# A change to a kernel

A Trainium2 kernel in Tile. Each change is traced through the code before it is run; then its result is given, and at the end why.

## The inputs

From the reference program:

~~~python
kernel_name = 'mk_adj_preln_d4_adj_128_3893f7'
~~~

The reference program's inputs, by name, type and shape:

~~~text
x: float32 [2708, 128]
adj: float32 [2708, 2708]
L1_gnn_msg_w: float32 [128, 256]
L1_gnn_msg_b: float32 [128]
L1_gnn_upd_w: float32 [128, 256]
L1_gnn_upd_b: float32 [128]
L1_gnn_ln_w: float32 [128]
L1_gnn_ln_b: float32 [128]
L2_gnn_W_msg: float32 [128, 128]
L2_gnn_b_msg: float32 [128]
L2_gnn_W_ih: float32 [384, 128]
L2_gnn_W_hh: float32 [384, 128]
L2_gnn_b_ih: float32 [384]
L2_gnn_b_hh: float32 [384]
L3_gnn_ff0_w: float32 [2, 128, 128]
L3_gnn_ff1_w: float32 [2, 128, 128]
L3_gnn_attn_w: float32 [2, 256]
L3_gnn_g1: float32 [128]
L3_gnn_b1: float32 [128]
L3_gnn_g2: float32 [128]
L3_gnn_b2: float32 [128]
~~~

## The kernel

This version passes the check below. Parts that the changes do not touch are left out, as marked.

~~~python
from contextlib import ExitStack
import concourse.bass as bass
import concourse.tile as tile
from concourse import mybir
from concourse._compat import with_exitstack
from concourse.masks import make_identity
F32 = mybir.dt.float32
BF16 = mybir.dt.bfloat16
AF = mybir.ActivationFunctionType
ALU = mybir.AluOpType
AX = mybir.AxisListType
U16 = mybir.dt.uint16
I32 = mybir.dt.int32
U8 = mybir.dt.uint8
PSUM = bass.MemoryType.PSUM
P = 128
N = 2708
D = 128
NT = (N + P - 1) // P
FULL = N // P
TAIL = N - FULL * P
CH = 512
CHUNKS = [(c, min(CH, N - c)) for c in range(0, N, CH)]
# ... lines 24 to 28 left out
NB = (N + JB - 1) // JB
S = 8
E = P
GROUPS = [(t, min(4, NT - t)) for t in range(0, NT, 4)]
# ... lines 33 to 38 left out
def listed_layers(ctx: ExitStack, tc: tile.TileContext, x, adj, w, out, flag):
    nc = tc.nc
    const = ctx.enter_context(tc.tile_pool(name="const", bufs=1))
    small = ctx.enter_context(tc.tile_pool(name="small", bufs=3))
    dram = ctx.enter_context(tc.tile_pool(name="dram", bufs=1, space=bass.MemoryType.DRAM))
    wdram = ctx.enter_context(tc.tile_pool(name="wdram", bufs=2, space=bass.MemoryType.DRAM))
    ps = ctx.enter_context(tc.tile_pool(name="ps", bufs=2, space=PSUM))
    def bank(name):
        return ps.tile([P, CH], F32, tag="ps", name=name)
    xs = const.tile([P, NT, D], F32, name="xs")
    h = const.tile([P, NT, D], F32, name="hs")
    adjT = dram.tile([P, NT, N], F32, name="adjT")
# ... lines 51 to 59 stand in the diff
    def load(pool, name, shape=None):
        t = pool.tile(list(shape or w[name].shape), F32, name=name)
        nc.sync.dma_start(t, w[name])
        return t
    def load_columns(pool, name):
        k = w[name].shape[0] // P
        t = pool.tile([P, k], F32, name=name)
        nc.sync.dma_start(t, w[name].rearrange("(k p) -> p k", p=P), allow_slow_non_contiguous=True)
        return t
    def load_rows(pool, name):
# ... lines 70 to 100 left out
    def turn(dst, p, rows, k, first=0, copy=None):
        for q in range(k):
            m = size(first + q)
            nc.tensor.transpose(p[:, q * P : q * P + m], rows(q)[0:m, :], ident[0:m, 0:m])
        n = span(first, k)[1]
        (copy or nc.vector.tensor_copy)(dst, p[:, 0:n])
    late = ctx.enter_context(tc.tile_pool(name="late", bufs=1))
    lists = ExitStack()
    keep = lists.enter_context(tc.tile_pool(name="keep", bufs=1))
    val = keep.tile([P, NT, NB, S], F32, name="val")
    col = keep.tile([P, NT, NB, S], U16, name="col")
    own = keep.tile([P, NT], F32, name="own")
    total = keep.tile([P, len(GROUPS) + 1, len(GROUPS)], F32, name="total")
    nc.gpsimd.memset(total, 0.0)
    nc.gpsimd.memset(own, 0.0)
    inv = keep.tile([P, NT], F32, name="inv_deg")
# ... lines 117 to 119 left out
    C = 4 * S + R + 1
    count = keep.tile([P, P], F32, name="count")
    nc.gpsimd.iota(count, [[1, P]], base=0, channel_multiplier=0, allow_small_or_imprecise_dtypes=True)
    count_h = keep.tile([P, P], BF16, name="count_h")
    nc.gpsimd.tensor_copy(count_h, count)
    ident_h = keep.tile([P, P], BF16, name="ident_h")
    nc.gpsimd.tensor_copy(ident_h, ident)
    part = keep.tile([P, 1], F32, name="part")
    nc.gpsimd.iota(part, [[0, 1]], base=0, channel_multiplier=1, allow_small_or_imprecise_dtypes=True)
    before = keep.tile([P, P], BF16, name="before")
    nc.gpsimd.tensor_scalar(before, count, part, None, ALU.is_gt)
# ... lines 131 to 137 stand in the diff
    for q in range(2):
        nc.gpsimd.tensor_copy(xb[q][:, :, 4 * S : 4 * S + R], part.unsqueeze(1).to_broadcast([P, NB, R]))
    LATER = NT - 3
    AT_ONCE = 3
    WIDE = 4
    def near_blocks(n):
        return range(n * P // JB, (n * P + size(n) - 1) // JB + 1)
    late_blocks = [(n, b) for n in range(LATER, NT - 1) for b in range(NB) if b not in near_blocks(n)]
    nc.gpsimd.memset(val[:, NT - 1, :, :], 0.0)
    nc.gpsimd.memset(col[:, NT - 1, :, :], 0.0)
    hT = keep.tile([D, N], F32, name="hT1")
    fix = lists.enter_context(tc.tile_pool(name="l1c", bufs=1))
# ... lines 150 to 158 left out
    def turn_rows(g):
        t, k = GROUPS[g]
        c, n = span(t, k)
        turn(hT[:, c : c + n], bank("p_h1"), lambda q: h[:, t + q, :], k, t, nc.scalar.copy)
    def blocks_of(g):
        return 4 * g, min(4, NB - 4 * g)
    def destinations(g):
        b0, bn = blocks_of(g)
        p = bank("p_d")
        pv = p.rearrange("p (b d) -> p b d", b=4)
        for b in range(b0, b0 + bn):
            k = width(b)
            nc.tensor.matmul(pv[0:k, b - b0, :], hT[:, b * JB : b * JB + k], msg_wT[:, 1, :], start=True, stop=True)
        whole = bn if width(b0 + bn - 1) == JB else bn - 1
        state["d", g] = [
            (pv[0:k, q0:q1, :], [d3[0:k, b0 + q0 : b0 + q1, q, :] for q in range(3)], q0, q1, k)
            for q0, q1, k in ((0, whole, JB), (whole, bn, width(NB - 1)))
            if q1 > q0
        ]
        for src, dst, q0, q1, k in state["d", g]:
            nc.scalar.copy(dst[0], src)
    def split_destinations(g):
        rest = d_rest
        for src, dst, q0, q1, k in state.pop(("d", g)):
            r = rest[0:k, q0:q1, :]
            nc.vector.tensor_tensor(r, src, dst[0], ALU.subtract)
            nc.scalar.copy(dst[1], r)
            nc.gpsimd.tensor_tensor(dst[2], r, dst[1], ALU.subtract)
    def sum_rows(t, k):
        for q in range(t, t + k):
            junk = pool.tile([P, D], F32, name="junk")
            nc.scalar.activation(junk, xs[:, q, :], AF.Copy, accum_out=flat[:, 0, q : q + 1])
        v = flat[:, 0, t : t + k]
        nc.gpsimd.tensor_scalar(v, v, -1.0 / D, None, ALU.mult)
    def sum_squares(t, k):
        for q in range(t, t + k):
            junk = pool.tile([P, D], F32, name="junk")
            nc.scalar.activation(
                junk, xs[:, q, :], AF.Square, bias=flat[:, 0, q : q + 1], accum_out=flat[:, 1, q : q + 1]
            )
        shift, ve, rstd, tmp = (flat[:, q, t : t + k] for q in range(4))
        nc.gpsimd.tensor_scalar(ve, ve, 1.0 / D, EPS, ALU.mult, ALU.add)
        nc.gpsimd.tensor_tensor(rstd, ve, minus_half[:, 0:k], ALU.pow)
        nc.gpsimd.tensor_tensor(tmp, rstd, rstd, ALU.mult)
        nc.gpsimd.tensor_tensor(tmp, tmp, ve, ALU.mult)
        nc.gpsimd.tensor_scalar(tmp, tmp, -0.5, 1.5, ALU.mult, ALU.add)
        nc.gpsimd.tensor_tensor(rstd, rstd, tmp, ALU.mult)
        nc.gpsimd.tensor_tensor(shift, shift, rstd, ALU.mult)
    def normal_rows(dst, t, k):
        scale_rows(
            [dst[:, q, 0:D] for q in range(t, t + k)], tiles_of(xs, t, k),
            flat[:, 2, t : t + k], flat[:, 0, t : t + k], AF.Relu,
        )
    RING = 4
    WINDOW = CH + 16 * (len(GROUPS) - 2)
    l0, ending = ExitStack(), ExitStack()
    ordered = ExitStack()
    lastp = ending.enter_context(tc.tile_pool(name="l0z", bufs=1, side="right"))
# ... lines 217 to 225 stand in the diff
    LAST = len(GROUPS) - 1
    last_sums = lastp.tile([P, 2, D + 1], F32, name="sums5")
    cuts, accs, nears = {}, {}, {}
    def window(c):
        return 4 * JB * c, min(CH * (c + 1), N)
    def load_cut(c, s):
        g0, gk = GROUPS[s]
        lo, hi = window(c)
        if c < LAST:
            a = rows_a.tile([P, 4, WINDOW], F32, name="a")
        else:
            a = lastp.tile([P, gk, hi - lo], F32, name=f"z{s}")
        cuts[c, s] = a
        if gk == 4 and (c, s) != (0, 0):
            nc.sync.dma_start(
                a[:, :, 0 : hi - lo], adj[g0 * P : (g0 + 4) * P, lo:hi].rearrange("(t p) e -> p t e", p=P)
            )
            return
        for n in range(g0, g0 + gk):
            m = size(n)
            nc.sync.dma_start(a[0:m, n - g0, 0 : hi - lo], adj[n * P : n * P + m, lo:hi])
    def mask_near(c, s):
        g0, gk = GROUPS[s]
        lo = window(c)[0]
        a = cuts[c, s]
        for n in range(g0, g0 + gk):
            m = size(n)
            for b in near_blocks(n):
                if b // 4 != c:
                    continue
                e, k = b * JB, width(b)
                e0, e1 = max(n * P, e), min(n * P + m, e + k)
                p = lastp if c == LAST else marked
                v = nears[n, b] = p.tile([P, JB], F32, name=f"near{n}_{b}" if c == LAST else "near")
                nc.gpsimd.tensor_copy(v[0:m, 0:k], a[0:m, n - g0, e - lo : e - lo + k])
                nc.gpsimd.tensor_tensor(
                    v[0:m, e0 - e : e1 - e], a[0:m, n - g0, e0 - lo : e1 - lo],
                    offdiag[0:m, e0 - n * P : e1 - n * P], ALU.mult,
                )
    def list_cut(c, s, n):
        m = size(n)
        lo = window(c)[0]
        units = []
        for b in range(4 * c, min(4 * c + 4, NB)):
            if b in near_blocks(n):
                units.append((b, nears.pop((n, b))[0:m, 0 : width(b)]))
            elif n < LATER:
                units.insert(0, (b, cuts[c, s][0:m, n - GROUPS[s][0], b * JB - lo : b * JB - lo + width(b)]))
        for k in range(0, len(units), 2):
            for b, v in units[k : k + 2]:
                nc.vector.max(val[0:m, n, b, :], v)
            for b, v in units[k : k + 2]:
                nc.vector.max_index(col[0:m, n, b, :], val[0:m, n, b, :], v)
    def work_cut(c, s):
        g0, gk = GROUPS[s]
        t0, tk = GROUPS[c]
        i0, iw = span(g0, gk)
# ... lines 283 to 296 stand in the diff
        js = list(range(t0, t0 + tk))
        turns = [js[q : q + 2] for q in range(0, tk, 2)] if gk < 4 == tk else [[j] for j in js]
        for js in turns:
            p = turnp.tile([P, CH], F32, name="p_T")
            k, n = size(js[0]), len(js)
            for i, j in enumerate(js):
                for q in range(gk):
                    m, e = size(g0 + q), j * P - lo
                    nc.tensor.transpose(
                        p[0:k, i * iw + q * P : i * iw + q * P + m], a[0:m, q, e : e + k], ident[0:m, 0:m]
                    )
            aT = turned.tile([P, CH], F32, name="aT")
            nc.scalar.copy(aT[0:k, 0 : n * iw], p[0:k, 0 : n * iw])
# ... lines 310 to 312 left out
            if c > 0 and todo and gk == 4:
# ... lines 314 to 316 left out
        e0, e1 = t0 * P - lo, t0 * P - lo + span(t0, tk)[1]
        whole = gk if gk == 4 else gk - 1
        sign = pool.tile([P, 4, CH], BF16, name="sign")
        nc.scalar.activation(
            sign[:, 0:whole, 0 : e1 - e0], a[:, 0:whole, e0:e1], AF.Sign, accum_out=total[:, s, c : c + 1]
        )
        if whole < gk:
            nc.scalar.activation(
                sign[0:TAIL, whole, 0 : e1 - e0], a[0:TAIL, whole, e0:e1], AF.Sign,
                accum_out=total[0:TAIL, s + 1, c : c + 1],
            )
        if c == s:
# ... lines 329 to 335 stand in the diff
                )
# ... lines 337 to 354 stand in the diff
        for q in range(k):
            nc.scalar.activation(part_x[:, q, :], sums_of(g, q), AF.Identity, scale=inv[:, t + q : t + q + 1])
        nc.gpsimd.tensor_tensor(xs[:, t : t + k, :], xs[:, t : t + k, :], part_x[:, 0:k, :], ALU.add)
    def enter(g):
        t, k = GROUPS[g]
        invert(g)
        for q in range(k):
            m = size(t + q)
            nc.vector.scalar_tensor_tensor(
                xs[0:m, t + q, :], sums_of(g, q)[0:m, :], inv[0:m, t + q : t + q + 1], xs[0:m, t + q, :],
                op0=ALU.mult, op1=ALU.add,
            )
        state["m", g] = moments(tiles_of(xs, t, k), "n1")
    def rows(g):
# ... lines 369 to 376 stand in the diff
        load_cut(0, s)
    nc.vector.tensor_scalar(offdiag, ident, -1.0, 1.0, ALU.mult, ALU.add)
    nc.gpsimd.memset(last_sums, 1.0)
    nc.gpsimd.memset(h0[:, :, D], 1.0)
    state["m", -1] = moments(tiles_of(xs, 0, 4), "n0")
# ... lines 382 to 390 stand in the diff
                [h0[:, q, 0:D] for q in range(4)], tiles_of(xs, 0, 4), *factors(*state.pop(("m", -1))), AF.Relu
# ... lines 392 to 405 stand in the diff
                ((normal_rows, 5),),
# ... lines 407 to 428 stand in the diff
            for v, name in ((upd_b, "upd_b"), (ln_w, "ln_w"), (ln_b, "ln_b"), (msg_b, "msg_b")):
                nc.sync.dma_start(v, w[name].partition_broadcast(P))
        if (c, s) == (2, 3):
            W_msgT, W_ihT, W_hhT = load(late, "W_msgT"), load(late, "W_ihT"), load(late, "W_hhT")
            b_msg, b_ih, b_hh = load_columns(late, "b_msg"), load_columns(late, "b_ih"), load_columns(late, "b_hh")
            ff0T, ff0, ff1T = load(late, "ff0T"), load(late, "ff0"), load(late, "ff1T")
            attn = load_columns(late, "attn")
            gain1, shift1, gain2, shift2 = (load_columns(late, v) for v in ("g1", "b1", "g2", "b2"))
# ... lines 437 to 450 stand in the diff
    gate_b = late.tile([P, 2], F32, name="gate_b")
    half_b = late.tile([P, 1], F32, name="half_b")
    NX = 2 * D + 4
    w_x = late.tile([P, NX], F32, name="w_x")
    def late_weights():
        nc.vector.tensor_tensor(gate_b, b_ih[:, 0:2], b_hh[:, 0:2], ALU.add)
        nc.vector.tensor_scalar(gate_b, gate_b, 0.5, None, ALU.mult)
        nc.vector.tensor_scalar(half_b, b_hh[:, 2:3], 0.5, None, ALU.mult)
        nc.vector.tensor_copy(w_x[:, 0 : 2 * D], ff0T)
# ... lines 460 to 464 left out
    with (
        tc.tile_pool(name="l1i", bufs=2, reuse_waits="tile") as work,
        tc.tile_pool(name="l1w", bufs=1, reuse_waits="tile") as once,
        tc.tile_pool(name="l1s", bufs=4, reuse_waits="tile") as selpool,
        tc.tile_pool(name="l1b", bufs=3, reuse_waits="tile") as three,
        tc.tile_pool(name="l1y", bufs=2, space=PSUM, reuse_waits="tile") as ypool,
        tc.tile_pool(name="l1m", bufs=2, space=PSUM, reuse_waits="tile") as mpool,
        tc.tile_pool(name="l1p", bufs=1, space=PSUM, reuse_waits="tile") as acc,
        tc.tile_pool(name="l1r", bufs=1, space=PSUM, reuse_waits="tile") as rpool,
    ):
        def split(dst, src, rest):
            nc.scalar.copy(dst[0], src)
            nc.vector.tensor_tensor(rest, src, dst[0], ALU.subtract)
            nc.scalar.copy(dst[1], rest)
            nc.gpsimd.tensor_tensor(dst[2], rest, dst[1], ALU.subtract)
        def count_rows(t):
            some = work.tile([P, NB, S], BF16, name="some")
            nc.vector.tensor_scalar(some, val[:, t, :, :], 0.0, None, ALU.is_gt)
            with nc.allow_low_precision("counts up to 8"):
                nc.vector.reduce_sum(rows_n[:, t, :], some, AX.X)
# ... lines 485 to 502 left out
        def list_late(t):
            units = state.pop(("late", t), [])
            for n, b, a in units:
                nc.vector.max(val[0 : size(n), n, b, :], a)
            for n, b, a in units:
                nc.vector.max_index(col[0 : size(n), n, b, :], val[0 : size(n), n, b, :], a)
        WIDE_AT = (len(late_blocks) + AT_ONCE - 1) // AT_ONCE + 1
        pieces = [(b, min(WIDE, NB - 1 - b)) for b in range(0, NB - 1, WIDE)]
        def load_wide():
            cols = state["wide"] = work.tile([P, WIDE, JB], F32, name="cols_a")
            for i, (b, k) in enumerate(pieces):
                nc.sync.dma_start(
                    cols[i * TAIL : (i + 1) * TAIL, 0:k, :],
                    adj[FULL * P : N, b * JB : (b + k) * JB].rearrange("r (b e) -> r b e", e=JB),
                )
        def list_wide():
            cols = state.pop("wide")
            tops = once.tile([P, WIDE, S], F32, name="tops")
            tops_at = once.tile([P, WIDE, S], U16, name="tops_at")
# ... lines 522 to 526 left out
            for i, (b, k) in enumerate(pieces):
                for dst, src in ((val, tops), (col, tops_at)):
# ... lines 529 to 531 left out
        def rank(t):
            p = rpool.tile([P, CH], F32, tag="r", name="p_r")
            nc.tensor.matmul(p[:, 0:NB], before, rows_n[:, t, :], start=True, stop=True)
            nc.vector.tensor_copy(ends[:, t, :], p[:, 0:NB])
            nc.vector.tensor_copy(ends4, p[:, 0:NB].unsqueeze(2).to_broadcast([P, NB, R]))
        def describe(t):
            x = xb[t % 2]
            rest = once.tile([P, NB, S], F32, name="v_r")
            split([x[:, :, q * S : (q + 1) * S] for q in range(3)], val[:, t, :, :], rest)
            nc.gpsimd.tensor_copy(x[:, :, 3 * S : 4 * S], col[:, t, :, :])
            nc.gpsimd.tensor_copy(x[:, :, C - 1], ends[:, t, :])
        def select_rows(t):
# ... lines 544 to 548 left out
        def finish_rows(t):
            sel = state[t]["sel"]
            nc.vector.tensor_tensor(sel, sel, later, ALU.subtract)
        def fetch(t, half):
# ... lines 553 to 560 left out
            nc.scalar.copy(
                st["lead"][:, half * HB : (half + 1) * HB, 0 : R + 1], y[:, :, 4 * S : C]
            )
            if half == 0:
                nc.scalar.copy(st["line"], y[:, 0:HP, 4 * S])
            st["ys"].append(y)
        def place(t):
# ... lines 568 to 571 left out
            hot = once.tile([P, NB, S], F32, name="hot")
            nc.vector.tensor_tensor(
                hot,
                count[:, 0:S].unsqueeze(1).to_broadcast([P, NB, S]),
                slot.unsqueeze(2).to_broadcast([P, NB, S]),
                ALU.is_equal,
            )
            picked = once.tile([P, NB, 4, S], F32, name="picked")
            for half, y in enumerate(st.pop("ys")):
                bs = slice(half * HB, (half + 1) * HB)
                nc.vector.tensor_tensor(
                    picked[:, bs, :, :],
                    y[:, :, 0 : 4 * S].rearrange("p b (q s) -> p b q s", s=S),
                    hot[:, bs, :].unsqueeze(2).to_broadcast([P, HB, 4, S]),
# ... lines 586 to 589 left out
            with nc.allow_low_precision("column numbers"):
                nc.vector.tensor_reduce(where[:, 0:NB], picked[:, :, 3, :], AX.X, ALU.max)
            nc.vector.reduce_sum(value, picked[:, :, 0:3, :], AX.XY)
# ... lines 593 to 610 left out
        def pass_on(t):
            st = state[t]
            p = rpool.tile([P, 2 * CH], BF16, tag="r", name="p_w")
            nc.tensor.transpose(p[:, 0:E], st.pop("where"), ident_h)
            turned = work.tile([NB, E], BF16, name="where_T")
            nc.scalar.copy(turned, p[0:NB, 0:E])
            passed = wdram.tile([NB, E], BF16, name="passed")
            nc.sync.dma_start(passed, turned)
            st["spread"] = once.tile([P, NB, E], BF16, name="spread")
            nc.sync.dma_start(
                st["spread"].rearrange("p b e -> p (b e)"), passed.rearrange("b e -> (b e)").partition_broadcast(P)
            )
        def columns(t):
            st = state[t]
            st["cols"] = work.tile([P, NB, E], BF16, name="cols")
            nc.vector.tensor_scalar(st["cols"], st.pop("spread"), part, None, ALU.is_equal)
# ... lines 627 to 635 left out
        def sources(k):
            if k not in projected:
                project(k)
            pv = projected.pop(k).rearrange("p (t c d) -> p t c d", t=2, c=2)
# ... lines 640 to 644 left out
            if m == P:
                bv = msg_b.unsqueeze(1).unsqueeze(1).to_broadcast([P, 2, 2, D])
                nc.vector.tensor_tensor(sb, pv, bv, ALU.add)
            else:
                for q in range(2):
                    mq = size(2 * k + q)
                    nc.vector.tensor_tensor(sb[0:mq, q, :, :], pv[0:mq, q, :, :], bv[0:mq, :, :], ALU.add)
# ... lines 652 to 692 left out
        def close_tile(t):
# ... lines 694 to 698 left out
            first, k = GROUPS[g]
            if t == first + k - 1:
                p = aggs[g]
                aggs[g] = once.tile([D, 4, P], F32, name="aggT")
                if m < P:
                    nc.scalar.copy(aggs[g][:, 0 : k - 1, :], p[:, 0 : k - 1, :])
                    nc.scalar.copy(aggs[g][:, k - 1, 0:m], p[:, k - 1, 0:m])
                else:
                    nc.scalar.copy(aggs[g][:, 0:k, :], p[:, 0:k, :])
        STEPS = 8
        ups, mixed = {}, {}
        def mix(g):
            t, k = GROUPS[g]
# ... lines 712 to 718 left out
        def update(g, step):
            t, k = GROUPS[g]
            if step == 0:
# ... lines 722 to 726 left out
                pv = mixed.pop(g).rearrange("p (t d) -> p t d", t=4)
                bv = upd_b.unsqueeze(1).to_broadcast([P, 4, D])
                whole = k if size(t + k - 1) == P else k - 1
                nc.vector.tensor_tensor(u[:, 0:whole, :], pv[:, 0:whole, :], bv[:, 0:whole, :], ALU.add)
                if whole < k:
                    nc.vector.tensor_tensor(u[0:TAIL, whole, :], pv[0:TAIL, whole, :], upd_b[0:TAIL, :], ALU.add)
                ups[g] = [u]
            u = ups[g][0]
            rows = tiles_of(u, 0, k)
            if step == 1:
                nc.scalar.activation(u[:, 0:k, :], u[:, 0:k, :], AF.Gelu)
            if step == 2:
                nc.vector.tensor_tensor(u[:, 0:k, :], u[:, 0:k, :], h[:, t : t + k, :], ALU.add)
                ups[g].append(moments(rows, "n1u"))
            if step in (3, 6):
                ups[g].append(factors(*ups[g].pop()))
            if step == 4:
                scale_rows(rows, rows, *ups[g].pop(), AF.Identity)
                for v, op in ((ln_w, ALU.mult), (ln_b, ALU.add)):
                    nc.gpsimd.tensor_tensor(u[:, 0:k, :], u[:, 0:k, :], v.unsqueeze(1).to_broadcast([P, k, D]), op)
            if step == 5:
                nc.vector.tensor_tensor(xs[:, t : t + k, :], xs[:, t : t + k, :], u[:, 0:k, :], ALU.add)
                ups[g].append(moments(tiles_of(xs, t, k), "n2"))
            if step == 7:
                scale_rows(tiles_of(h, t, k), tiles_of(xs, t, k), *ups[g].pop(), AF.Relu)
                ups.pop(g)
        def updates(t):
            for g, (first, k) in enumerate(GROUPS):
# ... lines 755 to 758 left out
        def period(t, between=()):
# ... lines 760 to 763 left out
            for k in range(GB):
# ... lines 765 to 768 left out
                if k == 0 and c:
                    pass_on(t + 1)
                if k == 1 and a:
                    rank(t + 3)
                if k == 1 and last:
                    gather(t - 1, GB - 2)
                elif k in (3, 5) and now:
# ... lines 776 to 781 left out
                elif k in (3, 5) and now:
                    gather(t, k - 2)
                if k == 1:
                    if now and t % 2 == 0 and t + 2 < NT:
                        project(t // 2 + 1)
                    for g, (first, n) in enumerate(GROUPS):
# ... lines 788 to 791 left out
                if k == 1 and a:
                    describe(t + 3)
                if k == 2:
                    if now and t % 2 == 0 and t + 2 < NT:
                        sources(t // 2 + 1)
                    if a:
                        select_rows(t + 3)
                    if now and t + 4 < NT:
                        count_rows(t + 4)
# ... lines 801 to 803 left out
                if k == 3 and c:
                    columns(t + 1)
                if k == 3 and b:
                    place(t + 2)
                if k == 4 and a:
                    finish_rows(t + 3)
                if k == 4:
                    load_late(t + 1)
                    if t + 1 == WIDE_AT:
                        load_wide()
                if k == GB - 1:
                    list_late(t)
                    if t == WIDE_AT:
                        list_wide()
        def fetch_both(t):
            for half in range(2):
                fetch(t, half)
# ... lines 821 to 844 stand in the diff
        for step, n in ((put_values, 0), (put_rest, 0), (finish_rows, 2)):
            step(n)
        if True:
            period(0)
            for t in range(1, NT + 1):
                period(t)
            for t in range(NT + 1, NT + 1 + STEPS):
                updates(t)
        ordered.close()
        puts.close()
        SETS = len(GROUPS) + 1
        lost = fix.tile([P, 4, NT], F32, name="lost1")
        nc.vector.reduce_sum(lost[:, 0, :], rows_n, AX.X)
        nc.vector.tensor_scalar(lost[:, 1, :], own, 0.0, None, ALU.is_gt)
# ... lines 859 to 862 left out
        nc.vector.reduce_sum(
            found[:, 0 : SETS - 2], lost[:, 0, 0 : NT - 2].rearrange("p (s t) -> p s t", t=4), AX.X
        )
        nc.vector.tensor_copy(found[:, SETS - 2 : SETS], lost[:, 0, NT - 2 : NT])
        nc.vector.reduce_sum(there, total, AX.X)
        nc.vector.tensor_tensor(there, there, found, ALU.not_equal)
        nc.vector.reduce_sum(flag, there, AX.X)
        over = fix.tile([P, 2], F32, name="over1")
        many = once.tile([P, NT, NB], BF16, tag="picked", name="many")
        nc.vector.tensor_tensor(many, ends, rows_n, ALU.add)
        nc.vector.tensor_scalar(many, many, float(E), None, ALU.is_gt)
        nc.vector.reduce_sum(over[:, 0:1], many, AX.XY)
        nc.vector.tensor_scalar(many, val[:, :, :, S - 1], 0.0, None, ALU.is_gt)
        nc.vector.reduce_sum(over[:, 1:2], many, AX.XY)
# ... lines 877 to 879 left out
    l3 = ctx.enter_context(tc.tile_pool(name="l3", bufs=1))
# ... lines 881 to 895 left out
    accs = ctx.enter_context(tc.tile_pool(name="l23p", bufs=1, space=PSUM))
# ... lines 897 to 921 left out
    def products(run, numbers, pool, ahead, before=None):
# ... lines 923 to 952 left out
    def banks_of(run, numbers):
        return [
            accs.tile([P, CH], F32, tag=f"acc{b}", name="att")[:, 0 : 3 * (D + 1)].rearrange("p (s d) -> p s d", s=3)
            for b in numbers[0 : (2 * run[1] + 2) // 3]
        ]
    def in_place(run, banks):
        r0, rn = run
        sums = [banks[s // 3][:, s % 3, :] for s in range(2 * rn)]
        inv3 = out_pool.tile([P, 2 * MOST], F32, name="inv3")
        for k in range(2):
            for q0, q1 in ((0, rn - 1), (rn - 1, rn)):
                m, s = size(r0 + q1 - 1), k * rn
                if q1 > q0:
                    nc.vector.reciprocal(
                        inv3[0:m, s + q0 : s + q1], banks[s // 3][0:m, (s + q0) % 3 : (s + q1 - 1) % 3 + 1, D]
                    )
        return sums, inv3, False
    def evacuate(run, banks):
# ... lines 971 to 977 left out
        while s < 2 * rn:
# ... lines 979 to 982 left out
            elif s + k - 1 in tails:
                k -= 1
            copy = nc.vector.tensor_copy if s // 3 % 3 == 2 else nc.scalar.copy
            copy(res[0:m, s : s + k, :], banks[s // 3][0:m, s % 3 : s % 3 + k, :])
            s += k
        nc.vector.reciprocal(inv3[:, 0 : 2 * rn], res[:, 0 : 2 * rn, D])
        return [res[:, s, :] for s in range(2 * rn)], inv3, True
    def close(run, sums, first):
        res, inv3, whole = sums
# ... lines 992 to 1004 left out
        rows = tiles_of(att, 0, n)
        mv = moments(rows, "n4")
        yield 4.5
        scale_rows(rows, rows, *factors(*mv), AF.Identity)
# ... lines 1009 to 1031 left out
        nc.gpsimd.tensor_scalar(less[:, 0:k0, :], xs[:, t0 : t0 + k0, :], -1.0, None, ALU.add)
# ... lines 1033 to 1043 left out
    def close_run(run, sums, apart=9):
        for first in range(0, run[1], 2):
            follow(close(run, sums, first))
            yield apart
    with (
        tc.tile_pool(name="l2a", bufs=3) as apool,
        tc.tile_pool(name="l2g", bufs=1) as pool,
        tc.tile_pool(name="l2z", bufs=2) as zpool,
        tc.tile_pool(name="l3v", bufs=4) as vpool,
        tc.manual_schedule(),
    ):
        def aggregate(t0, k0, pa, j0):
            c, n = span(t0, k0)
            jn = min(PIECE, NT - j0)
            a = apool.tile([P, PIECE, CH], F32, name="a2")
# ... lines 1059 to 1063 left out
            nc.vector.tensor_scalar(mask[:, j0 : j0 + most, c : c + n], a[:, 0:most, 0:n], 0.0, None, ALU.is_gt)
            if most < jn:
                m = size(j0 + most)
                nc.gpsimd.tensor_scalar(
                    mask[0:m, j0 + most, c : c + n], a[0:m, most, 0:n], 0.0, None, ALU.is_gt
                )
            for j in range(j0, j0 + jn):
# ... lines 1071 to 1074 left out
                spend(n / CH)
                advance()
        def finish_chunk(t0, k0, pa):
            c, n = span(t0, k0)
            u = n / CH
            aggc = pool.tile([D, CH], F32, tag="t2", name="aggc")
            nc.scalar.copy(aggc[:, 0:n], pa[:, 0:n])
            hc = zpool.tile([D, CH], F32, name="hc")
            turn(hc[:, 0:n], bank("p_h2"), lambda q: h[:, t0 + q, :], k0, t0, nc.scalar.copy)
# ... lines 1084 to 1091 left out
            msg = pool.tile([D, CH], F32, name="msg")
            nc.scalar.activation(msg[:, 0:n], p[:, 0:n], AF.Relu, bias=b_msg[:, 0:1])
            prz = [accs.tile([P, CH], F32, tag=f"acc{2 + k}", name="p_rz") for k in range(2)]
            ph = accs.tile([P, CH], F32, tag="acc4", name="p_hn")
            pi = accs.tile([P, CH], F32, tag="acc5", name="p_in")
            nc.tensor.matmul(ph[:, 0:n], W_hhT[:, 2 * D : 3 * D], hc[:, 0:n], start=True, stop=True)
            half_n = pool.tile([D, CH], F32, tag="t1", name="half_n")
# ... lines 1099 to 1101 left out
            gate = pool.tile([D, 2, CH], F32, name="gate")
# ... lines 1103 to 1107 left out
            nn = pool.tile([D, CH], F32, tag="t2", name="nn")
# ... lines 1109 to 1114 left out
            y = pool.tile([D, CH], F32, tag="t1", name="y2")
# ... lines 1116 to 1125 left out
            for q0, q1, m in ((0, whole, P), (whole, k0, TAIL)):
                if q1 > q0:
                    xv = xs[0:m, t0 + q0 : t0 + q1, :]
                    pv = p[0:m, q0 * D : q1 * D].rearrange("p (q d) -> p q d", d=D)
                    nc.vector.tensor_tensor(xv, xv, pv, ALU.add)
            x_rows, h_rows = tiles_of(xs, t0, k0), tiles_of(h3, t0, k0)
# ... lines 1132 to 1140 left out
            zT = zpool.tile([D, CH], F32, name="z3T")
# ... lines 1142 to 1147 left out
            for q in range(k0):
# ... lines 1149 to 1155 left out
                nc.scalar.copy(score[0:m, t, :], p[0:m, 2 * D : NX])
# ... lines 1157 to 1171 left out
            nc.scalar.copy(turned[0 : 2 * k0, :], p[0 : 2 * k0, 0:P])
# ... lines 1173 to 1180 left out
        for g, (t0, k0) in enumerate(GROUPS):
            pa = accs.tile([P, CH], F32, tag=f"acc{g % 2}", name="p_agg")
# ... lines 1183 to 1190 left out
    out_pool = ctx.enter_context(tc.tile_pool(name="l3o", bufs=2))
    wide = out_pool.tile([P, 2, NT * 4], F32, name="wide")
    sv = score.rearrange("p t c -> p (t c)")
    nc.vector.tensor_scalar(wide[:, 0, :], sv, LIMIT, None, ALU.is_gt)
    nc.vector.tensor_scalar(wide[:, 1, :], sv, -LIMIT, None, ALU.is_lt)
    over = out_pool.tile([P, 1], F32, name="over3")
    nc.vector.reduce_sum(over, wide, AX.XY)
# ... lines 1198 to 1201 left out
    with tc.tile_pool(name="l3w", bufs=5) as wpool, tc.manual_schedule():
# ... lines 1203 to 1212 left out
def dense_layers(ctx: ExitStack, tc: tile.TileContext, x, adj, w, out):
    nc = tc.nc
    const = ctx.enter_context(tc.tile_pool(name="const", bufs=1))
    small = ctx.enter_context(tc.tile_pool(name="small", bufs=4))
    ps = ctx.enter_context(tc.tile_pool(name="ps", bufs=2, space=PSUM))
    def bank(name):
        return ps.tile([P, CH], F32, tag="ps", name=name)
    xs = const.tile([P, NT, D], F32, name="xs")
    hs = const.tile([P, NT, D + 1], F32, name="hs")
    h = hs[:, :, 0:D]
    nc.vector.memset(xs[:, NT - 1, :], 0.0)
    nc.vector.memset(hs[:, :, D : D + 1], 1.0)
    nc.sync.dma_start(xs[:, 0:FULL, :], x[0 : FULL * P, :].rearrange("(t p) d -> p t d", p=P))
    nc.sync.dma_start(xs[0:TAIL, FULL, :], x[FULL * P : N, :])
# ... lines 1227 to 1255 left out
    def layer_norm(dst, src, groups, relu=False, gain=None, shift=None):
        with tc.tile_pool(name="ln", bufs=1) as pool:
# ... lines 1258 to 1261 left out
            nc.vector.reduce_sum(mean, src, AX.X)
# ... lines 1263 to 1265 left out
            nc.vector.reduce_sum(var, sq, AX.X)
            nc.vector.tensor_scalar(var, var, 1.0 / D, EPS, ALU.mult, ALU.add)
            nc.scalar.activation(tmp, var, AF.Sqrt)
            nc.vector.reciprocal(rstd, tmp)
# ... lines 1270 to 1276 left out
            elif gain is None:
# ... lines 1278 to 1282 left out
    def rows_to_T(dst, rows):
        for t0 in range(0, NT, 4):
            p = bank("p_rT")
            ts_ = range(t0, min(t0 + 4, NT))
            for k, t in enumerate(ts_):
                nc.tensor.transpose(p[:, k * P : k * P + size(t)], rows[0 : size(t), t, :], ident[0 : size(t), 0 : size(t)])
            c = min(4 * P, N - t0 * P)
            nc.vector.tensor_copy(dst[:, t0 * P : t0 * P + c], p[:, 0:c])
    def block_T(dst, src, n, evacuate):
        for t0 in range(0, NT, 4):
# ... lines 1293 to 1296 left out
            pv = p.rearrange("p (k n) -> p k n", n=P)
            whole = sum(size(t) == P for t in ts_)
            evacuate(dst[:, t0 : t0 + whole, 0:n], pv[:, 0:whole, 0:n])
            if whole < len(ts_):
                evacuate(dst[0:TAIL, FULL, 0:n], pv[0:TAIL, whole, 0:n])
    layer_norm(h, xs, NT, relu=True)
    with tc.tile_pool(name="l0", bufs=3) as pool, tc.tile_pool(name="l0p", bufs=6, space=PSUM) as acc:
        G = 3
        for e0 in range(0, NT, G):
# ... lines 1306 to 1308 left out
            for n0 in range(0, FULL, 7):
# ... lines 1310 to 1313 left out
            nc.sync.dma_start(a[0:TAIL, FULL, 0:cw], adj[FULL * P : N, c0 : c0 + cw])
            accs = [acc.tile([P, D + 1], F32, tag="acc", name="acc0") for _ in es]
            for n in range(NT):
                for k, e in enumerate(es):
                    nc.tensor.matmul(
                        accs[k][0 : size(e), :],
# ... lines 1320 to 1324 left out
            for k, e in enumerate(es):
# ... lines 1326 to 1328 left out
                nc.vector.reciprocal(inv, accs[k][0:m, D : D + 1])
# ... lines 1330 to 1332 left out
                nc.vector.scalar_tensor_tensor(
                    xs[0:m, e, :], accs[k][0:m, 0:D], inv, xs[0:m, e, :], op0=ALU.mult, op1=ALU.add
                )
    layer_norm(h, xs, NT, relu=True)
    with tc.tile_pool(name="l1", bufs=1) as keep:
        hT = keep.tile([D, N], F32, name="hT1")
        sT = keep.tile([D, N], F32, name="sT")
        dT = keep.tile([D, N], F32, name="dT")
        agg = keep.tile([D, 2, N], F32, name="agg1")
# ... lines 1342 to 1349 left out
        with (
            tc.tile_pool(name="l1a", bufs=1) as apool,
            tc.tile_pool(name="l1s", bufs=2) as spool,
            tc.tile_pool(name="l1r", bufs=3) as rpool,
            tc.tile_pool(name="l1g", bufs=3) as gpool,
            tc.tile_pool(name="l1p", bufs=2, space=PSUM) as bpool,
        ):
            for t in range(NT):
# ... lines 1358 to 1365 left out
                for r0 in range(0, m, 4):
                    rows = rpool.tile([P, N], BF16, name="rows")
                    for q in range(4):
                        nc.sync.dma_start(rows[32 * q : 32 * q + 3, :], parts[r0 + q : r0 + q + 1, :, :])
                    for q in range(4):
# ... lines 1371 to 1373 left out
                        for s in range(2):
                            b = bpool.tile([P, 3 * CH], F32, name="b")
                            for c in range(0, HALF, CH):
                                n = min(CH, HALF - c)
                                nc.tensor.matmul(
                                    b[:, c : c + n],
                                    ones[32 * q : 32 * q + 3, :],
                                    rows[32 * q : 32 * q + 3, s * HALF + c : s * HALF + c + n],
# ... lines 1382 to 1390 left out
        u = keep.tile([P, NT, D], F32, name="u1")
# ... lines 1392 to 1400 left out
        layer_norm(u, u, NT, gain=ln_w, shift=ln_b)
        nc.vector.tensor_tensor(xs, xs, u, ALU.add)
    layer_norm(h, xs, NT, relu=True)
    with tc.tile_pool(name="l2", bufs=1) as keep:
        hT = keep.tile([D, N], F32, name="hT2")
        aggT = keep.tile([D, N], F32, name="agg2")
        rows_to_T(hT, h)
        bias = keep.tile([P, 2], F32, name="bias2")
        nc.vector.tensor_tensor(bias, b_ih[:, 0:2], b_hh[:, 0:2], ALU.add)
        with (
            tc.tile_pool(name="l2a", bufs=3) as apool,
            tc.tile_pool(name="l2t", bufs=2) as tpool,
            tc.tile_pool(name="l2p", bufs=2, space=PSUM) as acc,
        ):
            for t in range(NT):
# ... lines 1416 to 1419 left out
                block_T(aT, a, m, nc.vector.tensor_copy if t % 2 else nc.scalar.copy)
# ... lines 1421 to 1425 left out
        with tc.tile_pool(name="l2g", bufs=2) as pool, tc.tile_pool(name="l2q", bufs=1, space=PSUM) as gates:
            for c, n in CHUNKS:
# ... lines 1428 to 1430 left out
                msg = pool.tile([P, CH], F32, name="msg")
                nc.scalar.activation(msg[:, 0:n], p[:, 0:n], AF.Relu, bias=b_msg[:, 0:1])
                rz = []
                for k in range(2):
                    p = gates.tile([P, CH], F32, name=f"p_rz{k}")
                    nc.tensor.matmul(p[:, 0:n], W_ihT[:, k * D : (k + 1) * D], msg[:, 0:n], start=True, stop=False)
                    nc.tensor.matmul(p[:, 0:n], W_hhT[:, k * D : (k + 1) * D], hc, start=False, stop=True)
                    gate = pool.tile([P, CH], F32, name=f"gate{k}")
# ... lines 1439 to 1441 left out
                pi = gates.tile([P, CH], F32, name="p_in")
                nc.tensor.matmul(pi[:, 0:n], W_ihT[:, 2 * D : 3 * D], msg[:, 0:n], start=True, stop=True)
                ph = gates.tile([P, CH], F32, name="p_hn")
                nc.tensor.matmul(ph[:, 0:n], W_hhT[:, 2 * D : 3 * D], hc, start=True, stop=True)
                nn = pool.tile([P, CH], F32, name="nn")
# ... lines 1447 to 1451 left out
                y = pool.tile([P, CH], F32, name="y2")
# ... lines 1453 to 1455 left out
                for k in range((n + P - 1) // P):
# ... lines 1457 to 1460 left out
                    nc.vector.tensor_tensor(xs[0:m, t, :], xs[0:m, t, :], p[0:m, 0:D], ALU.add)
    layer_norm(h, xs, NT, relu=True)
    with tc.tile_pool(name="l3", bufs=1) as keep:
        hh = keep.tile([P, NT, 2, D], F32, name="hh")
        dst = keep.tile([P, 2, N], F32, name="dst")
        src = keep.tile([P, 2, NT], F32, name="src")
        att = keep.tile([P, NT, 2, D], F32, name="att")
        nc.vector.memset(att[:, NT - 1, :, :], 0.0)
        with tc.tile_pool(name="l3n", bufs=1) as pre:
# ... lines 1470 to 1478 left out
            for k in range(2):
                hhT = pre.tile([D, N], F32, name="hhT")
                for c, n in CHUNKS:
# ... lines 1482 to 1485 left out
                    nc.scalar.copy(hhT[:, c : c + n], p[:, 0:n])
                spread = pre.tile([P, P], F32, name="spread")
                nc.vector.tensor_copy(spread, attn[:, 2 * k + 1 : 2 * k + 2].to_broadcast([P, P]))
                for c, n in CHUNKS:
                    p = bank("p_sd")
                    nc.tensor.matmul(p[:, 0:n], spread, hhT[:, c : c + n], start=True, stop=True)
# ... lines 1492 to 1499 left out
        with (
            tc.tile_pool(name="l3a", bufs=2) as apool,
            tc.tile_pool(name="l3e", bufs=3) as epool,
            tc.tile_pool(name="l3t", bufs=2) as tpool,
            tc.tile_pool(name="l3p", bufs=2, space=PSUM) as acc,
        ):
            for t in range(NT):
# ... lines 1507 to 1512 left out
                for k in range(2):
# ... lines 1514 to 1519 left out
                    nc.vector.reduce_max(top, ev, AX.X)
# ... lines 1521 to 1526 left out
                    nc.vector.reciprocal(inv, total)
                    eT = tpool.tile([P, NT, P], F32, name="eT")
                    block_T(eT, e, m, nc.scalar.copy)
# ... lines 1530 to 1540 left out
        with tc.tile_pool(name="l3o", bufs=3) as pool:
            for t in range(NT):
# ... lines 1543 to 1563 left out
                nc.vector.scalar_tensor_tensor(
                    xs[0:m, t, :], el[0:m, 0:D], 0.5, xs[0:m, t, :], op0=ALU.mult, op1=ALU.add
                )
                nc.sync.dma_start(out[t * P : t * P + m, :], xs[0:m, t, :])
def kernel(**inputs):
# ... lines 1569 to 1607 left out
    with tile.TileContext(nc) as tc:
        with tc.tile_pool(name="flag", bufs=1) as pool:
# ... lines 1610 to 1612 left out
            with tc.tile_pool(name="flagp", bufs=1, space=PSUM) as one:
# ... lines 1614 to 1623 left out
~~~

## The check

Each version is built for the chip and then run in the instruction-level simulator with its race detector on. The run must end, and the outputs must be finite and agree with the reference within bounds. A version can fail by a data race, a semaphore race, a deadlock, NaN or inf, wrong values, a read of memory that it has not written, or a refusal by the build. The simulator fills memory that was never written with NaN and refuses most reads of bytes that still belong to an earlier tile. Tile gives a tile its slot at its first write; tiles of one tag take their slots in the order in which the code first writes them, while other ready work may be reordered; a deadlock over slots is found when the kernel is built.

## Change 1, to the kernel above

~~~diff
--- before.py
+++ after.py
@@ -51,9 +51,8 @@
     nc.vector.memset(xs[:, NT - 1, :], 0.0)
     nc.sync.dma_start(xs[:, 0:4, :], x[0 : 4 * P, :].rearrange("(t p) d -> p t d", p=P))
     def load_rest():
-        for t, k in GROUPS[1:-1]:
+        for t, k in ((4, 8), (12, FULL - 12)):
             nc.sync.dma_start(xs[:, t : t + k, :], x[t * P : (t + k) * P, :].rearrange("(t p) d -> p t d", p=P))
-        nc.sync.dma_start(xs[:, FULL - 1, :], x[(FULL - 1) * P : FULL * P, :])
         nc.sync.dma_start(xs[0:TAIL, FULL, :], x[FULL * P : N, :])
     ident = const.tile([P, P], F32, name="ident")
     make_identity(nc, ident)
@@ -131,7 +130,7 @@
     ends4 = keep.tile([P, NB, R], BF16, name="ends4")
     rows_n = keep.tile([P, NT, NB], BF16, name="rows_n")
     ends = keep.tile([P, NT, NB], BF16, name="ends")
-    some4 = keep.tile([P, 4, NB, S], BF16, name="some4")
+    some4 = keep.tile([P, 3, NB, S], BF16, name="some4")
     later = keep.tile([P, NB, E], BF16, name="later")
     nc.gpsimd.memset(later, 0.0)
     xb = [keep.tile([P, NB, C], BF16, name=f"xb{q}") for q in range(2)]
@@ -217,9 +216,9 @@
     rows_a = l0.enter_context(tc.tile_pool(name="l0", bufs=RING))
     once0 = l0.enter_context(tc.tile_pool(name="l0h", bufs=1))
     pool = l0.enter_context(tc.tile_pool(name="l0k", bufs=2))
-    marked = l0.enter_context(tc.tile_pool(name="l0n", bufs=6))
+    marked = l0.enter_context(tc.tile_pool(name="l0n", bufs=8))
     turned = l0.enter_context(tc.tile_pool(name="l0t", bufs=7))
-    sump = l0.enter_context(tc.tile_pool(name="l0p", bufs=2, space=PSUM))
+    sump = l0.enter_context(tc.tile_pool(name="l0p", bufs=4, space=PSUM))
     turnp = l0.enter_context(tc.tile_pool(name="l0q", bufs=2, space=PSUM))
     h0 = once0.tile([P, NT, D + 1], F32, name="h0")
     offdiag = once0.tile([P, P], F32, name="offdiag")
@@ -283,14 +282,16 @@
         lo = window(c)[0]
         a = cuts[c, s]
         if s == 0:
-            accs[c] = sump.tile([P, 2 * CH], F32, name="sums")
-        pv = accs[c].rearrange("p (b x) -> p b x", b=2)[:, :, 0 : 2 * (D + 1)].rearrange("p b (q d) -> p b q d", q=2)
+            accs[c] = [
+                sump.tile([P, CH], F32, name="sums")[:, 0 : 2 * (D + 1)].rearrange("p (q d) -> p q d", q=2)
+                for _ in range(0, tk, 2)
+            ]
         def products(n):
             m = size(n)
             for q in range(tk):
                 k, e = size(t0 + q), (t0 + q) * P - lo
                 nc.tensor.matmul(
-                    pv[0:k, q // 2, q % 2, :], a[0:m, n - g0, e : e + k], h0[0:m, n, :],
+                    accs[c][q // 2][0:k, q % 2, :], a[0:m, n - g0, e : e + k], h0[0:m, n, :],
                     start=(n == 0 and q % 2 == 0), stop=(n == NT - 1), skip_group_check=True,
                 )
         todo = list(range(g0, g0 + gk))
@@ -329,7 +330,7 @@
             for q in range(gk):
                 m = size(g0 + q)
                 e = (g0 + q) * P - lo
-                dg = marked.tile([P, P], F32, name="dg", bufs=4)
+                dg = marked.tile([P, P], F32, name="dg", bufs=2)
                 nc.gpsimd.tensor_tensor(dg[0:m, 0:m], a[0:m, q, e : e + m], ident[0:m, 0:m], ALU.mult)
                 nc.scalar.activation(
                     dg[0:m, 0:m], dg[0:m, 0:m], AF.Copy, accum_out=own[0:m, g0 + q : g0 + q + 1]
@@ -337,18 +338,13 @@
     def invert(g):
         t, k = GROUPS[g]
         r = inv[:, t : t + k]
-        if k == 4:
-            sums = accs[g].rearrange("p (b x) -> p b x", b=2)[:, :, 0 : 2 * (D + 1)]
-            sums = sums.rearrange("p b (q d) -> p b q d", q=2)[:, :, :, D]
-            nc.vector.reciprocal(r.rearrange("p (b q) -> p b q", b=2), sums)
-        else:
-            nc.vector.reciprocal(r, last_sums[:, 0:k, D])
+        for b in range(0, k, 2):
+            sums = last_sums if g == LAST else accs[g][b // 2]
+            nc.vector.reciprocal(r[:, b : b + 2], sums[:, :, D])
         nc.vector.tensor_scalar(lim[:, 0:k], r, FMAX, None, ALU.min)
         nc.vector.scalar_tensor_tensor(r, r, FMAX, lim[:, 0:k], op0=ALU.is_le, op1=ALU.mult)
     def sums_of(g, q):
-        if g == LAST:
-            return last_sums[:, q, 0:D]
-        return accs[g][:, q // 2 * CH + q % 2 * (D + 1) : q // 2 * CH + q % 2 * (D + 1) + D]
+        return (last_sums if g == LAST else accs[g][q // 2])[:, q % 2, 0:D]
     def spread(g):
         t, k = GROUPS[g]
         part_x = pool.tile([P, 4, D], F32, bufs=1, name="part_x")
@@ -369,8 +365,6 @@
         t, k = GROUPS[g]
         scale_rows(tiles_of(h, t, k), tiles_of(xs, t, k), *factors(*state.pop(("m", g))), AF.Relu)
     ordered.enter_context(tc.manual_schedule())
-    nc.vector.memset(xs[:, NT - 1, :], 0.0)
-    nc.sync.dma_start(xs[:, 0:4, :], x[0 : 4 * P, :].rearrange("(t p) d -> p t d", p=P))
     load_cut(0, 0)
     load_rest()
     for s in range(1, RING):
@@ -382,9 +376,9 @@
     for q in range(2):
         nc.gpsimd.memset(wheres[q], 0.0)
     order = [(c, s) for c in range(LAST) for s in range(len(GROUPS))]
+    mask_near(0, 0)
     for i, (c, s) in enumerate(order):
         g0, gk = GROUPS[s]
-        mask_near(c, s)
         list_cut(c, s, g0)
         if i == 0:
             scale_rows(
@@ -392,14 +386,20 @@
             )
         for n in range(g0 + 1, g0 + gk):
             list_cut(c, s, n)
-        work_cut(c, s)
+        if c > 0 and s == 0:
+            invert(c - 1)
+        if i + 1 < len(order):
+            mask_near(*order[i + 1])
         if i > 0 and i - 1 + RING < len(order):
             load_cut(*order[i - 1 + RING])
-        if c == LAST - 1:
+        if c == LAST - 2:
             load_cut(LAST, s)
+        if i == 0:
+            sum_rows(*GROUPS[1])
+        work_cut(c, s)
         if c == 0:
             for stage, g in (
-                ((sum_rows, 1), (sum_rows, 2), (sum_squares, 1), (sum_rows, 3), (sum_squares, 2), (normal_rows, 1)),
+                ((sum_rows, 2), (sum_squares, 1), (sum_rows, 3), (sum_squares, 2), (normal_rows, 1)),
                 ((sum_rows, 4), (sum_squares, 3), (normal_rows, 2)),
                 ((sum_rows, 5), (sum_squares, 4), (normal_rows, 3)),
                 ((sum_squares, 5), (normal_rows, 4)),
@@ -407,22 +407,22 @@
                 (),
             )[s]:
                 stage(h0, *GROUPS[g]) if stage is normal_rows else stage(*GROUPS[g])
-        elif s == 0:
-            invert(c - 1)
+        elif s == 1:
+            spread(c - 1)
         elif s == 2:
-            spread(c - 1)
+            sum_rows(*GROUPS[c - 1])
         elif s == 3:
-            sum_rows(*GROUPS[c - 1])
+            sum_squares(*GROUPS[c - 1])
         elif s == 4:
-            sum_squares(*GROUPS[c - 1])
-        elif s == 5:
             normal_rows(h, *GROUPS[c - 1])
+        else:
+            turn_rows(c - 1)
         if c > 1 and s == 0:
-            turn_rows(c - 2)
-        if c > 1 and s == 1:
             destinations(c - 2)
-        if c > 1 and s == 3:
+        if c > 1 and s == 2:
             split_destinations(c - 2)
+        if c == LAST - 1 and s > 0:
+            work_cut(LAST, s - 1)
         if (c, s) == (0, 3):
             nc.sync.dma_start(msg_wT, w["msg_wT"])
             nc.sync.dma_start(upd_wT, w["upd_wT"])
@@ -437,14 +437,10 @@
             nc.gpsimd.tensor_copy(src_self[:, 0, :], msg_wT[:, 0, :])
             nc.gpsimd.tensor_tensor(src_self[:, 1, :], msg_wT[:, 0, :], msg_wT[:, 1, :], ALU.add)
     enter(LAST - 1)
-    for s in range(len(GROUPS)):
-        work_cut(LAST, s)
-        if s == 1:
-            turn_rows(LAST - 2)
-        if s == 3:
-            destinations(LAST - 2)
+    destinations(LAST - 2)
+    work_cut(LAST, LAST)
     for q, k in ((0, P), (1, TAIL)):
-        nc.scalar.copy(last_sums[0:k, q, :], accs[LAST][0:k, q * (D + 1) : (q + 1) * (D + 1)])
+        nc.scalar.copy(last_sums[0:k, q, :], accs[LAST][0][0:k, q, :])
     for s in range(len(GROUPS)):
         mask_near(LAST, s)
     l0.close()
@@ -821,24 +817,24 @@
         def put_rest(t):
             for k in range(1, GB):
                 put_more(t, k)
-        def list_last(s):
-            g0, gk = GROUPS[s]
-            for n in range(g0, g0 + gk):
-                list_cut(LAST, s, n)
-        def count_first(_):
-            nc.vector.tensor_scalar(some4, val[:, 0:4, :, :], 0.0, None, ALU.is_gt)
+        def list_last(n):
+            list_cut(LAST, n // 4, n)
+        def count_next(_):
+            nc.vector.tensor_scalar(some4, val[:, 1:4, :, :], 0.0, None, ALU.is_gt)
             with nc.allow_low_precision("counts up to 8"):
-                nc.vector.reduce_sum(rows_n[:, 0:4, :], some4, AX.X)
+                nc.vector.reduce_sum(rows_n[:, 1:4, :], some4, AX.X)
         def close_lists(_):
             ending.close()
         puts = ExitStack()
         for step, n in (
-            (list_last, 0), (count_first, 0), (rank, 0), (rows, 4), (select_rows, 0), (describe, 0), (turn_rows, 4),
-            (list_last, 1), (finish_rows, 0), (fetch_both, 0), (split_destinations, 3), (enter, 5), (rank, 1),
-            (destinations, 4), (select_rows, 1), (place, 0), (pass_on, 0), (sources, 0), (split_destinations, 4),
-            (rows, 5), (describe, 1), (list_last, 2), (turn_rows, 5), (destinations, 5), (finish_rows, 1),
-            (fetch_both, 1), (columns, 0), (split_destinations, 5), (place, 1), (rank, 2), (select_rows, 2),
-            (list_last, 3), (describe, 2), (list_last, 4), (list_last, 5), (close_lists, 0),
+            (list_last, 0), (count_rows, 0), (rank, 0), (list_last, 1), (select_rows, 0), (describe, 0), (rows, 4),
+            (list_last, 2), (list_last, 3), (count_next, 0), (turn_rows, 4), (split_destinations, 3),
+            (finish_rows, 0), (fetch_both, 0), (rank, 1), (destinations, 4), (enter, 5), (place, 0), (pass_on, 0),
+            (sources, 0), (select_rows, 1), (split_destinations, 4), (rows, 5), (describe, 1),
+            *((list_last, n) for n in range(4, 10)), (columns, 0), (turn_rows, 5), (destinations, 5),
+            (finish_rows, 1), (fetch_both, 1), (rank, 2), (split_destinations, 5), (place, 1), (select_rows, 2),
+            *((list_last, n) for n in range(10, 16)), (describe, 2), *((list_last, n) for n in range(16, NT)),
+            (close_lists, 0),
         ):
             step(n)
         putpool = puts.enter_context(tc.tile_pool(name="l1q", bufs=2, reuse_waits="tile"))
~~~

### Trace

1. The diff, hunk by hunk:
 - `load_rest` loads xs tiles 4..11 and 12..20 in two DMAs, then the tail.
 - `some4` shrinks to 3 tiles.
 - `marked` goes from 6 to 8 bufs. `sump` becomes 4 tiles of one bank.
 - `accs[c]` becomes a list of [P,2,D+1] views, and `products` indexes it.
 - `dg` goes from 4 to 2 bufs.
 - `invert` and `sums_of` index the lists.
 - A repeated xs memset and DMA is dropped.
 - In the loop, `mask_near` runs one cut ahead, `invert` and `load_cut` precede `work_cut`, and LAST is loaded at c=3.
 - The stage chain by s is shifted by one, with a closing `else: turn_rows(c - 1)`. `work_cut(LAST, s-1)` enters the loop.
 - The code after the loop keeps `destinations(3)` and `work_cut(5,5)`.
 - The listing steps go per tile, with `count_rows(0)` and `count_next`.

2. Constants. N=2708, NT=22, FULL=21, TAIL=20, GROUPS=(0,4),(4,4),(8,4),(12,4),(16,4),(20,2), LAST=5. The JB line is left out. WINDOW=512+64=576 must hold 2560-16·JB at c=4, which fits JB=124, NB=22.

3. x loads. 4+8=12 and 12+9=21, so tiles 4..20 are covered. Tiles 0..3 and the tail memset remain in the context lines at the top. The removed pair was a duplicate. Closed.

4. PSUM. ps 2 + sump 4 + turnp 2 = 8 banks, as before (2 + 2·2 + 2). A view holds 2·129=258 fp32, under 512. For q=0 at n=0 `start` clears the bank's bits; q=1 at n=0 finds them clear and overwrites, as the Trainium skill's PSUM page states. q=2 starts the second tile, and q=3 follows. Closed.

5. Are sump slots free when reused? c=0 takes slots 0,1; c=1 takes 2,3; c=2 takes 0,1; c=3 takes 2,3; c=4 takes 0,1; c=5 takes 2. The tiles of c=3 are read by `invert(3)` at (4,0) and `spread(3)` at (4,1). `work_cut(LAST, 0)` comes after that spread in the same trip. The readers precede the new write, so no cycle arises.

6. Shapes in `invert`. `r[:, b:b+2]` is [P,2] and `sums[:, :, D]` is [P,2]. For g=5, `last_sums` was memset to 1.0 and then filled from `accs[LAST][0]`. Closed.

7. Near tiles. Rows n=0..3 touch blocks {0,1},{1,2},{2,3},{3,4}, so `mask_near(0,0)` makes 7 tiles, with 8 bufs. (1,0) makes one (n=3, b=4), popped by `list_cut(1,0,3)` before `mask_near(1,1)` makes 7. `offdiag` is written before `mask_near(0, 0)`. Bytes: near +2·512, dg −2·512. With dg at 2 bufs the third GpSimd write waits on the first ScalarE activation, whose inputs come earlier. Closed.

8. Ring. At i=1 `load_cut(order[4])` takes the slot of order[0], whose last reader `work_cut(0,0)` is earlier. `mask_near(order[2])` reads a tile from the initial loads. At a middle i, cut i+1 was loaded at trip i-2. Cuts (5,s) are loaded at c=3 and used from c=4 on. Closed.

9. Stage chain at c=0. `sum_rows(1)` runs at i=0 before `work_cut`, then `sum_squares` and `normal_rows(h0)` for group 1, before `work_cut(0,1)`. Same data, closed.

10. Stage chain at c>0. The code reads `if c == 0: ... elif s == 1: spread ... elif s == 2: sum_rows ... elif s == 3: sum_squares ... elif s == 4: normal_rows(h, ...) else: turn_rows(c - 1)`. Which s reach the `else`? s=5 does, as the sequence needs. s=0 does as well: the old `elif s == 0` branch is gone, and the new `if c > 0 and s == 0: invert(c - 1)` is a separate statement above `work_cut`. At (1,0), therefore, `turn_rows(0)` runs.

11. What does it read? `turn_rows(0)` transposes `h[:, 0..3, :]`, with `h = const.tile([P, NT, D], F32, name="hs")`. The early `scale_rows` at i=0 and all of c=0 write `h0`, another tile. The first printed write of h rows 0..3 is `normal_rows(h, *GROUPS[0])` at (1,4). A clear of h in left-out lines cannot be seen; no printed line writes these rows earlier. The loop stands under `manual_schedule`, and the reader precedes the writer in the code, so no dependency can put the write first. TensorE reads unwritten SBUF, and `nc.scalar.copy` puts the result in hT[:, 0:512].

12. Is the result used? At (1,5) `turn_rows(0)` rewrites these columns. `destinations(0)` at (2,0) needs columns 0..495, which are right by then. At (2,0) the same stray call reads h rows 4..7, also unwritten, and fills columns 512..1023, which `destinations(0)` does not touch. The garbage never reaches an output, so the values alone would be right. The read itself remains: 128x512 fp32 of unwritten bytes, repeated for c=1..4.

13. LAST. `work_cut(LAST, 0..4)` runs in the loop and `(5,5)` after it, six in all. `turn_rows(3)` ends at (4,5), before `destinations(3)`. Its bank is held until `split_destinations(3)`, with only `turn_rows(4)` between, in the other ps slot. Closed.

14. Listing steps. `list_last(0)` precedes `count_rows(0)`; `list_last` 1, 2 and 3 precede `count_next`, which writes rows_n 1..3 before `rank(1)`. `period(0)` counts tile 4. n//4 gives the group, 21//4=5. `place(0)` frees both y slots before `fetch_both(1)`, and `describe(2)` rewrites xb[0] after `fetch_both(0)`. `enter(5)` precedes `rows(5)` and `close_lists`. Closed.

15. Weighing. The one fault is certain on every schedule: the `else` catches s=0, so h is transposed before any printed write. The likely stop is at (1,0) on a read of never-written memory. It may also show as NaN on the way. A pass would need either a hidden clear of h or tolerance of a dead NaN read.

Verdict before the run: it reads memory that it has not written, or goes out of bounds (chance of passing: 13 in 100).

### Result

The version produced NaN or inf.

~~~text
NonfiniteError: p_h1_931 has 65536 nan elements, 100%
~~~

## Trying a fix

Steps 10 and 11 found this fault. In the message, `p_h1_931` is a tile of `bank("p_h1")`, which only `turn_rows` makes; its 65536 NaN elements are 128 x 512, four transposed tiles of `h` rows read unwritten. The closing `else` must admit s = 5 only.

~~~diff
--- before.py
+++ after.py
@@ -416,5 +416,5 @@
         elif s == 4:
             normal_rows(h, *GROUPS[c - 1])
-        else:
+        elif s == 5:
             turn_rows(c - 1)
         if c > 1 and s == 0:
~~~

With `elif s == 5`, `turn_rows(c - 1)` runs once for each c from 1 to 4, after `normal_rows(h, ...)` at s = 4 has written its rows, and at s = 0 the chain does nothing. Tiles of tag `ps` become fewer and nothing is added. The remaining risk is a second fault that the early stop hid, in the listing steps or in a left-out line. The trace closed the printed ones, so a pass is likely. Chance of passing: 86 in 100.

The patched version passed the check.

The pass confirms that restricting the branch to s = 5 removes the fault; the patched version was not run on a chip. The patch cures it: the transposes of unwritten rows are gone, and those that follow `normal_rows` stay. It adds no order and gives up no part of the change or overlap that the change needs. The run tested the hunks together, so none is proven alone.

## Why change 1 failed

The rule that decides the case comes from the code and the check's NaN fill: a transpose of rows that nothing has written carries that fill into PSUM. That the reported tile is from the call at (1, 0) is likely; the message names no trip.

Before the change every branch for c > 0 named its s, s = 1 had none, there was no `else`, and `turn_rows(c - 2)` ran after `normal_rows` of the same group.

By the printed code, the stray calls would not change the outputs on a chip. `turn_rows(c - 1)` at s = 5 rewrites the `hT` columns, and the `destinations` calls made before that stop at column 496(c - 1), below 512(c - 1).

The trace in hindsight. Steps 10 and 11 found the cause. Step 15 is false in "The likely stop is at (1,0) on a read of never-written memory": the check stopped on NaN in `p_h1_931`, which the step gave only as a second way. The result settles step 11's doubt about a hidden clear of `h`: 65536 NaN elements exclude one for the group that was read. Step 12's finding that the garbage reaches no output follows from the code; not run. Step 2 inferred JB = 124, whose line is left out; 2560 − 16·124 = 576 agrees with `WINDOW`. No second fault was named, and the patched version passes with everything else that the trace closed.

To carry over. When a branch is moved out of an if/elif chain and the chain now ends in `else`, list every loop value that reaches the `else`, and check that what it reads has been written by that trip.
